# A change to a kernel

A Trainium2 kernel in raw Bass. Each change is traced through the code before it is run; then its result is given, and at the end why.

## The inputs

From the reference program:

~~~python
kernel_name = 'mk_prb_d1_jaxref_r4_a6d52a'
~~~

The reference program's inputs, by name, type and shape:

~~~text
L0_attn_x: float32 [1, 4096, 256]
L0_attn_Wq: float32 [256, 256]
L0_attn_bq: float32 [256]
L0_attn_Wk: float32 [256, 256]
L0_attn_bk: float32 [256]
L0_attn_Wv: float32 [256, 256]
L0_attn_bv: float32 [256]
L0_attn_Wo: float32 [256, 256]
L0_attn_bo: float32 [256]
L0_attn_gamma: float32 [256]
L0_attn_beta: float32 [256]
L0_attn_W1: float32 [256, 1024]
L0_attn_b1: float32 [1024]
L0_attn_W2: float32 [1024, 256]
L0_attn_b2: float32 [256]
L0_ffn_gate_w: float32 [8, 256]
L0_ffn_gate_b: float32 [8]
L0_ffn_up_w: float32 [8, 816, 256]
L0_ffn_up_b: float32 [8, 816]
L0_ffn_gp_w: float32 [8, 816, 256]
L0_ffn_gp_b: float32 [8, 816]
L0_ffn_down_w: float32 [8, 256, 816]
L0_ffn_down_b: float32 [8, 256]
~~~

## The kernel

This version passes the check below. Parts that the changes do not touch are left out, as marked.

~~~python
import concourse.bass as bass
from concourse import mybir
from collections import namedtuple
from contextlib import ExitStack
import numpy as np
F32, F32R = mybir.dt.float32, mybir.dt.float32r
I32, U32 = mybir.dt.int32, mybir.dt.uint32
ALU, ACT, AX = mybir.AluOpType, mybir.ActivationFunctionType, mybir.AxisListType
ds = bass.ds
P = 128
S, D, H, DH, WIN = 4096, 256, 8, 32, 64
KC = D // P
# ... lines 13 to 16 left out
GT = 4
# ... lines 18 to 28 left out
NB = (2 * S - E) // BT + E
# ... lines 30 to 44 left out
C_ID, C_TRI, C_ONE, C_REV, C_TOK, C_BLK = 0, P, 2 * P, 3 * P, 3 * P + E, 3 * P + E + NT
C_EPS = C_BLK + NB
# ... lines 47 to 77 left out
LEADING, OPENING, CLOSING, TRAILING = Turn("lead", 0, 0), Turn("first", 0, 0), Turn("last", NG - 1, NG - 2), Turn("tail", NG, NG - 1)
# ... lines 79 to 87 left out
def m_use(name, turn):
    n = SEGMENTS[turn.seg].index(name)
    return n % 2, uses_before(turn, lambda uses: len(uses) // 2) + n // 2
# ... lines 91 to 95 left out
PAIRS = 4
# ... lines 97 to 101 left out
def program(nc, x, wq, wk, wv, wo, w1, w2, gate, rows, cols, gu_rec, dw_rec, bi_rec, const, out):
# ... lines 103 to 105 left out
    with ExitStack() as ctx:
        def sems(names):
            return [ctx.enter_context(nc.semaphore(n)) for n in names.split()]
# ... lines 109 to 113 left out
        bank = [ctx.enter_context(nc.psum_tensor(f"bank{i}", [P, 512], F32)) for i in range(8)]
        s_bank, t_bank, m_bank = bank[0:PAIRS], bank[4:6], bank[6:8]
# ... lines 116 to 118 left out
        ident, eps = cst[:, C_ID:C_ID + P], cst[:, C_EPS:C_EPS + 1]
# ... lines 120 to 144 left out
        wide_share = tile("wide_share", [2, D])
        least, total, share = (tile(n, [2, KC, PAIRS]) for n in ("least", "total", "share"))
# ... lines 147 to 165 left out
        pt = tile("pt", [PAIRS, 4, P])
        shares = tile("shares", [2, D])
        ot = tile("ot", [KC, P])
        x2 = tile("x2", [GT, D])
        xb = tile("xb", [GT, D])
        st2, mv2, sd2, rs2 = tile("st2", [GT, 6]), tile("mv2", [GT, 2]), tile("sd2", [GT]), tile("rs2", [GT])
        x2t_h, x2t_l = (tile(n, [KC, GN], F32R) for n in ("x2t_h", "x2t_l"))
        h1 = tile("h1", [2, GN])
        h_h, h_l = (tile(n, [FC1, GN], F32R) for n in ("h_h", "h_l"))
        second.close()
        dense.close()
        third, tile = phase()
        raw_gu = tile("raw_gu", [2, GUW])
        xr = tile("xr", [2, 2, REC])
        raw_dw = tile("raw_dw", [2, DWW])
        bias = tile("bias", [2, BIW])
        assert 2 * GUW <= 3 * 2 * KC * D + WT * D + 2 * KC * WN
        gu_s = tile("gu_s", [2, 2, GUW], F32R)
        dw_s = tile("dw_s", [2, 2, DWW], F32R)
        ht = tile("ht", [2, 2, FCH, BT], F32R)
        xt_h, xt_l = (tile(n, [2, KC, BT], F32R) for n in ("xt_h", "xt_l"))
        gs, hf = (tile(n, [4, BT]) for n in ("gs", "hf"))
        ys = tile("ys", [2, 2, D])
        dest = tile("dest", [4], U32)
        wgt = tile("wgt", [2, 2])
        third.close()
        fourth, tile = phase()
        yg = tile("yg", [YB, 2, GT, D])
        fourth.close()
        const_loaded, small_loaded, zrec_ready, xs_filled, pads_filled = sems("const_loaded small_loaded zrec_ready xs_filled pads_filled")
        wraw_loaded = sems("wraw_loaded_0 wraw_loaded_1")
        wraw_hi, wraw_split = sems("wraw_hi wraw_split")
        xg_loaded = sems("xg_loaded_0 xg_loaded_1 xg_loaded_2 xg_loaded_3")
        xt_stored = sems("xt_stored_0 xt_stored_1 xt_stored_2 xt_stored_3")
        stats6, stats_ready, sd_ready, rstd_ready, shift_ready, xn_ready = sems("stats6 stats_ready sd_ready rstd_ready shift_ready xn_ready")
        xt_full, xt_copied, gate_zero, gate_full, lt_copied, logits_full = sems("xt_full xt_copied gate_zero gate_full lt_copied logits_full")
        route, route_exp, slots_ready, counts_kept, starts_ready, slot_step = sems("route route_exp slots_ready counts_kept starts_ready slot_step")
        staged, = sems("staged")
        scattered = sems("scattered_0 scattered_1")
        win_loaded, xw_hi, xw_split, xres_loaded = sems("win_loaded xw_hi xw_split xres_loaded")
        m_full, m_free = sems("m_full_0 m_full_1"), sems("m_free_0 m_free_1")
        m_hi, = sems("m_hi")
# ... lines 208 to 214 stand in the diff
        gu_loaded, dw_loaded, bi_loaded, xr_loaded = (sems(f"{n}_0 {n}_1") for n in ("gu_loaded", "dw_loaded", "bi_loaded", "xr_loaded"))
        gu_hi, gu_hi_act, gu_split, dw_hi, dw_split, dw_split_pool = sems("gu_hi gu_hi_act gu_split dw_hi dw_split dw_split_pool")
        ct_full, ct_hi, ct_split = sems("ct_full ct_hi ct_split")
        gu_full, gs_ready, z_ready, hf_ready, hhi_ready, h_split, pad_high = sems("gu_full gs_ready z_ready hf_ready hhi_ready h_split pad_high")
        y_full, y_ready, y_kept = sems("y_full y_ready y_kept")
        y_sent = sems("y_sent_0 y_sent_1")
        yg_loaded = sems("yg_loaded_0 yg_loaded_1 yg_loaded_2 yg_loaded_3")
        sum_1, sum_2, out_stored = sems("sum_1 sum_2 out_stored")
        x_g = x.rearrange("(g t p) d -> g p t d", t=GT, p=P)
        out_g = out.rearrange("(g t p) d -> g p t d", t=GT, p=P)
        DENSE = [(wq, wq_s, KC, D), (wk, wk_s, KC, D), (wv, wv_s, KC, D), (w1, w1_s, KC, F1), (w2, w2_s, FC1, D)]
        passed = dict(zip((mybir.EngineType.SP, mybir.EngineType.Pool, mybir.EngineType.DVE), sems("passed_sp passed_pool passed_dve")))
        def one(ap):
            return ap.rearrange("p o d -> p (o d)")
        def spread(ap, shape):
            return ap.rearrange("p (n o) -> p n o", o=1).to_broadcast(shape)
        def across(ap, shape):
            return ap.rearrange("p (o n) -> p o n", o=1).to_broadcast(shape)
        def wait_first_done(eng):
            for stored in xt_stored:
                eng.wait_ge(stored, 16 * (NG // GH))
            eng.wait_ge(xn_ready, NT)
            eng.wait_ge(logits_full, 2)
            eng.wait_ge(wraw_split, len(DENSE))
        def wait_dense_done(eng):
            b, n = m_use("Y3", TRAILING)
            eng.wait_ge(m_free[b], n + 1)
            for k in range(2):
                eng.wait_ge(scattered[k], 16 * NT)
        def ring(c):
            return c % 3 if c < FCH - 1 else 3
        def before(b, c):
            n = FCH * b + (c - 2 if 3 <= c < FCH - 1 else c - 3 if c < 3 else 0)
            return None if isinstance(b, int) and n <= 0 else n
        def settle(eng):
            eng.sem_inc(passed[eng.engine])
        def through(b, p, n):
            return (b - p) * (n // 2) + n
        def blocks_of(eng, body):
            body(0, 0)
            body(1, 1)
# ... lines 256 to 268 left out
        def _(sp):
# ... lines 270 to 347 left out
            def turn(at):
                b, n = m_use("Y3", at)
# ... lines 350 to 360 left out
            b, n = m_use("V4", Turn("mid", NG - 2, NG - 3))
# ... lines 362 to 366 left out
            b, n = m_use("O3", CLOSING)
# ... lines 368 to 408 left out
        def _(pool):
            def load_dense(n):
                src, _, chunks, width = DENSE[n]
# ... lines 412 to 426 left out
            for n, (_, dst, chunks, width) in enumerate(DENSE):
# ... lines 428 to 445 left out
            b, n = m_use("V4", LEADING)
# ... lines 447 to 454 left out
            for n in range(5):
                dst, ahead = other[n % 2], 1 << n
                follow(nc.gpsimd.tensor_tensor(dst[:, ahead:NT, :], src[:, ahead:NT, :], src[:, 0:NT - ahead, :], ALU.add))
                follow(nc.gpsimd.tensor_copy(dst[:, 0:ahead, :], src[:, 0:ahead, :]))
# ... lines 459 to 549 left out
        def _(act):
# ... lines 551 to 558 left out
            def copy_group(g):
                act.wait_ge(xt_full, g + 1)
                if g >= GH:
                    act.wait_ge(gate_full, 1)
                    act.wait_ge(xt_stored[g % GH], 16)
                for k in range(KC):
                    nc.scalar.activation(xt[:, g % GH, k, :], bank[2 * (g % 2) + k][:, :], ACT.Copy).then_inc(xt_copied, 1)
            def copy_logits(h):
                act.wait_ge(gate_full, h + 1)
                nc.scalar.activation(lt[:, h, :], bank[4 + h][:, :], ACT.Copy).then_inc(lt_copied, 1)
            act.wait_ge(const_loaded, 16)
            sqrt_group(0)
            for g in range(NG):
                if g + 1 < NG:
                    sqrt_group(g + 1)
                normalise_group(g)
                if g >= 1:
                    copy_group(g - 1)
                if g == GH + 2:
                    copy_logits(0)
            copy_group(NG - 1)
            copy_logits(1)
            def full(name, at):
                b, n = m_use(name, at)
                act.wait_ge(m_full[b], n + 1)
                return m_bank[b]
            def q_copy(at, c):
                b, _ = m_use(f"Q{c}", at)
                bk = full(f"Q{c}", at)
                nc.scalar.activation(q[:, c, :], bk[:, :], ACT.Identity, bias=nbq[:, c:c + 1], scale=-SCALE).then_inc(m_free[b], 1)
            def v_copy(at, j):
                b, n = m_use(f"V{j}", at)
                bk = full(f"V{j}", at)
                nc.scalar.activation(v[:, j, :, :], bk[:, 0:D].rearrange("p (h d) -> p h d", d=DH), ACT.Copy).then_inc(m_free[b], 1)
            def v_front(at):
                b, n = m_use("V1", at)
                act.wait_ge(m_full[b], n + 1)
                nc.scalar.activation(v[:, 0, :, :], v[:, GT, :, :], ACT.Copy).then_inc(v_kept, 1)
            def probs(at, j, r):
                n = tile_at(at, j)
                act.wait_ge(masked, n * H + (2 * r + 2))
                for c in range(KC):
                    h = r + 4 * c
                    nc.scalar.activation(sm[:, j % 2, h, :], sm[:, j % 2, h, :], ACT.Exp, bias=least[:, j % 2, c, r:r + 1], scale=-1.0,
# ... lines 603 to 614 stand in the diff
                    nc.scalar.activation(x2t_h[:, :, n * BT:(n + 1) * BT], bk[:, :].rearrange("p (k c) -> p k c", k=KC), ACT.Copy).then_inc(m_hi, 1)
            def gelu(at):
                for c in range(FC1):
                    bk = full(f"F{c}", at)
                    b, n = m_use(f"F{c}", at)
                    if c >= 2:
                        act.wait_ge(gelu_split, at.g * FC1 + (c - 1))
                    nc.scalar.activation(h1[:, c % 2, :], bk[:, :], ACT.Gelu, bias=col[:, 4 + c:5 + c]).then_inc(m_free[b], 1)
                    act.wait_ge(m_free[b], n + 1)
                    nc.scalar.activation(h_h[:, c, :], h1[:, c % 2, :], ACT.Copy).then_inc(gelu_hi, 1)
            act.wait_ge(small_loaded, 16 * SMALL)
            nc.scalar.activation(nbq[:, :], col[:, 0:KC], ACT.Copy, scale=-SCALE).then_inc(nbq_ready, 1)
            act.wait_ge(nbq_ready, 1)
            for c in range(KC):
# ... lines 629 to 663 stand in the diff
                        nc.scalar.activation(r1[6][:, :], r1[5][:, :], ACT.Exp).then_inc(route_exp, 1)
                if more:
                    act.wait_ge(v_kept, g + 1)
                    v_copy(at, 4)
                act.wait_ge(ln_stats, g * GT + GT)
                nc.scalar.activation(sd2[:, :], mv2[:, :, 1], ACT.Sqrt, bias=eps).then_inc(ln_sd, 1)
                x2_hi(at)
                gelu(at)
            turns_of(act, turn)
            wait_dense_done(act)
            def rows_hi(b, p):
                act.wait_ge(ct_full, b + 1)
                nc.scalar.activation(xt_h[:, p], bank[4][:, :].rearrange("p (k c) -> p k c", k=KC), ACT.Copy).then_inc(ct_hi, 1)
            def gate_bias(b, p, c):
                act.wait_ge(gu_full, b * FCH + (c + 1))
                if c < FCH - 1:
                    nc.scalar.activation(gs[:, ring(c), :], bank[ring(c)][:, 0:BT], ACT.Identity, bias=bias[:, p, c:c + 1]).then_inc(gs_ready, 1)
                else:
                    nc.scalar.activation(gs[WIN:WIN + FR, 3, :], bank[3][0:FR, 0:BT], ACT.Identity, bias=bias[0:FR, p, c:c + 1]).then_inc(gs_ready, 1)
            def silu(b, p, c):
                m = P if c < FCH - 1 else FR
                act.wait_ge(z_ready, b * FCH + (c + 1))
                nc.scalar.activation(hf[0:m, ring(c), :], hf[0:m, ring(c), :], ACT.Silu).then_inc(hf_ready, 1)
                if c == 0 and (not isinstance(b, int) or b >= 2):
                    act.wait_ge(y_full, b - 1)
                act.wait_ge(hf_ready, b * FCH + (c + 1))
                nc.scalar.activation(ht[0:m, p, 0, c, :], hf[0:m, ring(c), :], ACT.Copy).then_inc(hhi_ready, 1)
            def gu_high(b, p, c):
                if c == FCH - GA:
                    act.wait_ge(gu_loaded[p], through(b, p, 16))
                    if not isinstance(b, int) or b >= 2:
                        act.wait_ge(gu_full, (b - 1) * FCH)
                nc.scalar.activation(gu_s[:, p, 0, gu_cols(c)], raw_gu[:, p, gu_cols(c)], ACT.Copy).then_inc(gu_hi_act, 1)
            def dw_high(b, p):
                act.wait_ge(dw_loaded[p], through(b, p, 48))
                if not isinstance(b, int) or b >= 2:
                    act.wait_ge(y_full, b - 1)
                for cs in (slice(0, DV * D), slice(DV * D, DWW)):
                    nc.scalar.activation(dw_s[:, p, 0, cs], raw_dw[:, p, cs], ACT.Copy).then_inc(dw_hi, 1)
            def body(b, p):
                act.wait_ge(bi_loaded[p], through(b, p, 16))
                more = not isinstance(b, int) or b < NB - 1
                for c in range(FCH + 1):
# ... lines 707 to 710 left out
                    if c == ROWS_AT and more:
                        rows_hi(b + 1, 1 - p)
                if more:
# ... lines 714 to 722 left out
        def _(dve):
# ... lines 724 to 783 left out
            def keep_counts(at):
                for n, part in enumerate((rt[3], rt[5])):
                    bk, free = full(f"C{n}", at)
                    nc.vector.tensor_copy(part[:, :, :], bk[:, 0:NT * E].rearrange("p (t e) -> p t e", e=E)).then_inc(free, 1)
                for n in range(2):
                    b, use = m_use(f"C{n}", at)
                    dve.wait_ge(m_free[b], use + 1)
                dve.sem_inc(counts_kept, 1)
            def route_starts():
# ... lines 793 to 797 left out
                for n in range(3):
                    dst, ahead = r8[1 + n], 1 << n
                    link(nc.vector.tensor_tensor(dst[:, ahead:E], src[:, ahead:E], src[:, 0:E - ahead], ALU.add))
                    link(nc.vector.tensor_copy(dst[:, 0:ahead], src[:, 0:ahead]))
# ... lines 802 to 807 left out
                link(nc.vector.tensor_scalar(rbs[0:1, :], rbs[0:1, :], float(E - 1), None, ALU.min))
                link(nc.vector.tensor_copy(new[0:1, :], cst[0:1, C_ONE:C_ONE + NB]))
                link(nc.vector.tensor_tensor(new[0:1, 2:NB], rbs[0:1, 2:NB], rbs[0:1, 0:NB - 2], ALU.not_equal))
                link(nc.vector.tensor_copy(blk_e[0:1, NB:2 * NB], new[0:1, :]))
                nc.vector.tensor_copy(blk_e[0:1, 0:NB], rbs[0:1, :]).then_inc(slots_ready, 1)
            def full(name, at):
                b, n = m_use(name, at)
                dve.wait_ge(m_full[b], n + 1)
                if name.startswith(HI):
                    dve.wait_ge(m_hi, hi_use(name, at) + 1)
                return m_bank[b], m_free[b]
            def k_lead(n):
                c, half = n // 2, n % 2
                bk, free = full(f"K{n}", LEADING)
                nc.vector.tensor_scalar(k[:, c, half * WN // 2:(half + 1) * WN // 2], bk[:, 0:WN // 2], col[:, 2 + c:3 + c], None, ALU.add).then_inc(free, 1)
            def k_front(at):
                full("K0", at)
                nc.vector.tensor_copy(k[:, :, 0:P], k[:, :, GN:WN]).then_inc(k_kept, 1)
                dve.wait_ge(k_kept, at.g + 1)
            def k_copy(at, c):
                bk, free = full(f"K{c}", at)
                nc.vector.tensor_scalar(k[:, c, P:WN], bk[:, :], col[:, 2 + c:3 + c], None, ALU.add).then_inc(free, 1)
            def add_bv(at):
                bk, free = full("BO", at)
                nc.vector.tensor_tensor(bo_b, bk[:, 0:D], bo_b, ALU.add).then_inc(free, 1)
                b, n = m_use("BO", at)
                dve.wait_ge(free, n + 1)
                dve.sem_inc(bo_ready, 1)
            def masked_min(at, j, pairs, mask):
                dve.wait_ge(s_full, tile_at(at, j) + 1)
                settle(dve)
                for r in pairs:
                    for c in range(KC):
                        h = r + 4 * c
                        nc.vector.tensor_tensor_reduce(out=sm[:, j % 2, h, :], in0=s_bank[r][:, c * 2 * P:(c + 1) * 2 * P], in1=mask, scale=1.0,
                                                       scalar=3e38, op0=ALU.add, op1=ALU.min, accum_out=least[:, j % 2, c, r:r + 1]).then_inc(masked, 1)
            def share_of(at, j):
                n = tile_at(at, j)
                dve.wait_ge(probs_ready, n * H + H)
                nc.vector.reciprocal(share[:, j % 2], total[:, j % 2]).then_inc(share_kept, 1)
                dve.wait_ge(share_kept, n + 1)
# ... lines 849 to 860 stand in the diff
                dve.wait_ge(xb_ready, at.g * GT + GT)
                nc.vector.tensor_tensor(x2[:, j, :], bk[:, 0:D], xb[:, j, :], ALU.add).then_inc(free, 1)
            def attention_stats(at, j):
                n = at.g * GT + (j + 1)
                b, use = m_use(f"A{j}", at)
                dve.wait_ge(m_free[b], use + 1)
                nc.vector.bn_stats(st2[:, j, :], x2[:, j, :]).then_inc(ln6, 1)
                dve.wait_ge(ln6, n)
                settle(dve)
                nc.vector.bn_aggr(mv2[:, j, :], st2[:, j, :]).then_inc(ln_stats, 1)
                dve.wait_ge(ln_stats, n)
                nc.vector.scalar_tensor_tensor(x2[:, j, :], x2[:, j, :], mv2[:, j, 0:1], gam_b, ALU.subtract, ALU.mult).then_inc(scaled, 1)
            def layernorm_scale(g):
                dve.wait_ge(ln_sd, g + 1)
                nc.vector.reciprocal(rs2[:, :], sd2[:, :]).then_inc(ln_rstd, 1)
                dve.wait_ge(ln_rstd, g + 1)
                dve.wait_ge(scaled, g * GT + GT)
            def layernorm(g, j):
                nc.vector.scalar_tensor_tensor(x2[:, j, :], x2[:, j, :], rs2[:, j:j + 1], bet_b, ALU.mult, ALU.add).then_inc(x2_ready, 1)
            def x2_lo(at, n):
                bk, free = full(f"X{n}", at)
                cs = slice(n * BT, (n + 1) * BT)
                nc.vector.tensor_tensor(x2t_l[:, :, cs], bk[:, :].rearrange("p (k c) -> p k c", k=KC), x2t_h[:, :, cs].bitcast(F32), ALU.subtract).then_inc(free, 1)
            def gelu_lo(g, c):
                dve.wait_ge(gelu_hi, g * FC1 + (c + 1))
                nc.vector.tensor_tensor(h_l[:, c, :], h1[:, c % 2, :], h_h[:, c, :].bitcast(F32), ALU.subtract).then_inc(gelu_split, 1)
            def dense_sum(at, j):
                if j == 0:
                    for k in range(2):
                        dve.wait_ge(scattered[k], at.f * (16 * GT) + 16 * GT)
                dve.wait_ge(x2_summed, at.f * GT + (j + 1))
                bk, free = full(f"Y{j}", at)
                nc.vector.tensor_tensor(one(xn[:, ds(at.f * GT + j, 1), :]), bk[:, 0:D], xres[:, j, :], ALU.add).then_inc(free, 1)
            dve.sem_inc(t_free[0], 1)
            dve.sem_inc(t_free[1], 1)
            for n in range(4):
                k_lead(n)
            route_first()
            masked_min(LEADING, GT, range(PAIRS), begin)
            add_bv(LEADING)
            def turn(at):
                g, more = at.g, at.seg != "last"
                for j in range(GT):
                    ahead = more or j < GT - 1
                    mask = end if at.seg == "last" and j == GT - 2 else mid
                    pt_copy(g, j)
                    if j == 0 and at.seg != "first":
                        gelu_lo(at.f, FC1 - 1)
                    if j:
# ... lines 910 to 918 stand in the diff
                    if j:
                        attention_stats(at, j - 1)
                    if j == 0 and at.seg == "first":
                        wait_first_done(dve)
                        route_second()
                    elif j == 1 and at.seg == "first":
                        keep_counts(at)
                    elif j == 0:
                        dense_sum(at, 0)
                        dense_sum(at, 1)
                    elif j == 1 and at.seg != "first":
                        dense_sum(at, 2)
                    normalise(at, j)
                    if more and j == 2:
                        k_copy(at, 1)
                    if at.seg == "first":
                        if j == 1:
                            route_starts()
                        elif j == 2:
                            route_weights()
                        elif j == 3:
                            route_blocks()
                if at.seg != "first":
                    dve.wait_ge(x2_summed, at.f * GT + GT)
                add_attention(at, GT - 1)
                attention_stats(at, GT - 1)
                layernorm_scale(g)
                for j in range(GT):
                    layernorm(g, j)
                if at.seg != "first":
                    dense_sum(at, GT - 1)
                x2_lo(at, 0)
                x2_lo(at, 1)
                for c in range(FC1 - 1):
                    gelu_lo(g, c)
            turns_of(dve, turn)
            gelu_lo(NG - 1, FC1 - 1)
            for j in range(GT):
                dense_sum(TRAILING, j)
            wait_dense_done(dve)
            for p in range(2):
# ... lines 960 to 998 left out
            def body(b, p):
                dve.wait_ge(bi_loaded[p], through(b, p, 16))
                more = not isinstance(b, int) or b < NB - 1
                for c in range(FCH):
                    if more and c < FCH - GA:
                        gu_high(b + 1, 1 - p, c)
                    up_times_gate(b, p, c)
                    if more and c < FCH - GA:
                        gu_low(b + 1, 1 - p, c)
                    if more and c == ROWS_AT:
                        rows_lo(b + 1, 1 - p)
                if more:
# ... lines 1011 to 1033 left out
        def _(pe):
# ... lines 1035 to 1039 left out
            def turn_group(g):
# ... lines 1041 to 1043 left out
                for k in range(KC):
                    for t in range(GT):
                        ins = nc.tensor.transpose(bank[2 * (g % 2) + k][:, t * P:(t + 1) * P], xn[:, g * GT + t, k * P:(k + 1) * P], ident)
# ... lines 1047 to 1053 left out
            def turn_logits(h):
                pe.wait_ge(lt_copied, h + 1)
                for t in range(GT):
                    ins = nc.tensor.transpose(bank[4 + h][:, t * P:(t + 1) * P], lt[:, h, t * P:(t + 1) * P], ident)
# ... lines 1058 to 1066 left out
            def take(name, at, after=()):
                b, n = m_use(name, at)
                for other in after:
                    bo, no = m_use(other, at)
                    if bo != b:
                        pe.wait_ge(m_free[bo], no + 1)
                if not isinstance(n, int) or n > 0:
                    pe.wait_ge(m_free[b], n)
                return m_bank[b], m_full[b]
            every = slice(None)
            def parts(w, k, cs):
                return [w[:, part, k, cs] for part in range(2)]
            def pair(h, l, *index):
                return [h[index], l[index]]
            def query(at, c):
                bk, full = take(f"Q{c}", at)
                for k in range(KC):
                    ins = passes(bk[:, :], parts(wq_s, k, slice(c * P, (c + 1) * P)), pair(xw_h, xw_l, every, k, slice(WIN, WIN + GN)), k == 0, k == KC - 1)
                ins.then_inc(full, 1)
            def keys_lead(n):
                c, half = n // 2, n % 2
                bk, full = take(f"K{n}", LEADING)
                for k in range(KC):
                    ins = passes(bk[:, 0:WN // 2], parts(wk_s, k, slice(c * P, (c + 1) * P)),
                                 pair(xw_h, xw_l, every, k, slice(half * WN // 2, (half + 1) * WN // 2)), k == 0, k == KC - 1)
                ins.then_inc(full, 1)
            def keys(at, c):
                bk, full = take(f"K{c}", at)
                for k in range(KC):
                    ins = passes(bk[:, :], parts(wk_s, k, slice(c * P, (c + 1) * P)), pair(xw_h, xw_l, every, k, slice(P, WN)), k == 0, k == KC - 1)
                ins.then_inc(full, 1)
            def values(at, j):
                bk, full = take(f"V{j}", at)
                for k in range(KC):
                    ins = passes(bk[:, 0:D], pair(xw_h, xw_l, every, k, slice(j * P, (j + 1) * P)), parts(wv_s, k, every), k == 0, k == KC - 1)
                ins.then_inc(full, 1)
            def scores(at, j):
                n = tile_at(at, j)
                if at.seg != "lead":
                    pe.wait_ge(masked, n * H)
                for c in range(KC):
                    for r in range(PAIRS):
                        rows = slice(r * DH, (r + 1) * DH)
                        ins = nc.tensor.matmul(s_bank[r][:, c * 2 * P:(c + 1) * 2 * P], q[rows, c, j % GT * P:(j % GT + 1) * P],
                                               k[rows, c, j % GT * P:(j % GT + 2) * P], start=True, stop=True)
                ins.then_inc(s_full, 1)
# ... lines 1113 to 1135 stand in the diff
                            ins = nc.tensor.matmul(bk[r * DH:(r + 1) * DH, c * P:(c + 1) * P], v[:, j + kb, r + 4 * c, :], pt[:, r, 2 * c + kb, :],
                                                   start=(kb == 0), stop=(kb == 1))
                ins.then_inc(full, 1)
            def out_project(at, j):
                bk, full = take(f"A{j}", at, (f"O{j}",))
                for k in range(KC):
                    ins = nc.tensor.matmul(bk[:, 0:D], ot[:, k, :], wo_s[:, k, :], start=(k == 0), stop=(k == KC - 1))
                ins.then_inc(full, 1)
            def turn_x2(at, n):
                bk, full = take(f"X{n}", at)
                for j in range(2 * n, 2 * n + 2):
                    pe.wait_ge(x2_ready, at.g * GT + (j + 1))
                    for k in range(KC):
                        ins = nc.tensor.transpose(bk[:, k * BT + (j % 2) * P:k * BT + (j % 2) * P + P], x2[:, j, k * P:(k + 1) * P], ident)
                ins.then_inc(full, 1)
            def widen(at):
                bk, full = take("F0", at)
                for n in range(2):
                    b, k = m_use(f"X{n}", at)
                    pe.wait_ge(m_free[b], k + 1)
                    cs = slice(n * BT, (n + 1) * BT)
                    for k in range(KC):
                        ins = passes(bk[:, cs], parts(w1_s, k, slice(0, P)), pair(x2t_h, x2t_l, every, k, cs), k == 0, k == KC - 1)
                ins.then_inc(full, 1)
                for c in range(1, FC1):
                    bk, full = take(f"F{c}", at)
                    for k in range(KC):
                        ins = passes(bk[:, :], parts(w1_s, k, slice(c * P, (c + 1) * P)), pair(x2t_h, x2t_l, every, k, every), k == 0, k == KC - 1)
                    ins.then_inc(full, 1)
            def narrow(at, j, chunks):
                for c in chunks:
                    if c == 0:
                        bk, full = take(f"Y{j}", at)
                    else:
                        b, _ = m_use(f"Y{j}", at)
                        bk, full = m_bank[b], m_full[b]
                    if j == 0:
                        pe.wait_ge(gelu_split, at.f * FC1 + (c + 1))
                    ins = passes(bk[:, 0:D], pair(h_h, h_l, every, c, slice(j * P, (j + 1) * P)), parts(w2_s, c, every), c == 0, c == FC1 - 1)
                if c == FC1 - 1:
                    ins.then_inc(full, 1)
            def counts(at):
                pe.wait_ge(route, ROUTE_PICKS)
                for n, ones in enumerate((C_TRI, C_ONE)):
                    bk, full = take(f"C{n}", at)
                    nc.tensor.matmul(bk[:, 0:NT * E], cst[:, ones:ones + P], rt[9][:, :, :].rearrange("p t e -> p (t e)"), start=True, stop=True).then_inc(full, 1)
            def project_bv(at):
                bk, full = take("BO", at)
                for k in range(KC):
                    bv = col[:, 2 * KC + FC1 + k:2 * KC + FC1 + k + 1].to_broadcast([P, P])
                    ins = nc.tensor.matmul(bk[:, 0:D], bv, wo_s[:, k, :], start=(k == 0), stop=(k == KC - 1))
                ins.then_inc(full, 1)
            pe.wait_ge(wraw_split, 3)
            pe.wait_ge(xw_split, 1)
            query(LEADING, 0)
            query(LEADING, 1)
            turn_logits(1)
            for n in range(4):
                keys_lead(n)
            values(LEADING, 0)
            values(LEADING, 1)
            for n in (2, 3):
                b, use = m_use(f"K{n}", LEADING)
                pe.wait_ge(m_free[b], use + 1)
            scores(LEADING, GT)
            for j in range(2, WT):
                values(LEADING, j)
            scores(OPENING, 1)
            project_bv(LEADING)
            for b in range(2):
                pe.wait_ge(m_free[b], len(LEAD) // 2)
            wait_first_done(pe)
            def turn(at):
                g, more = at.g, at.seg != "last"
                def fill(j, *chunks):
                    if at.seg != "first":
                        narrow(at, j, chunks)
                def begin_slot(j):
                    turn_probs(at, j, 0)
                    turn_probs(at, j, 1)
                    if j:
                        out_project(at, j - 1)
# ... lines 1218 to 1224 stand in the diff
                fill(1, *range(FC1))
                times_v(at, 0)
                scores(at, 2)
                begin_slot(1)
                if at.seg == "first":
                    counts(at)
                fill(2, 0, 1, 2, 3)
                half_slot(1)
                fill(2, 4, 5, 6, 7)
                times_v(at, 1)
                scores(at, 3)
                begin_slot(2)
                if more:
                    pe.wait_ge(xw_split, g + 2)
                    query(at, 0)
                half_slot(2)
                if more:
                    query(at, 1)
                    keys(at, 0)
                times_v(at, 2)
                if more:
                    keys(at, 1)
                    values(at, 1)
                    b, use = m_use("K1", at)
                    pe.wait_ge(m_free[b], use + 1)
                    scores(at, GT)
                begin_slot(3)
                if more:
                    values(at, 2)
                half_slot(3)
                times_v(at, 3)
                if more:
                    values(at, 3)
                out_project(at, 3)
                if more:
                    values(at, 4)
                fill(3, *range(FC1))
                turn_x2(at, 0)
                if more:
                    scores(at, GT + 1)
                turn_x2(at, 1)
                if at.seg == "first":
                    pe.wait_ge(slot_step, ROUTE_SLOTS)
                widen(at)
            turns_of(pe, turn)
            for j in range(GT):
                narrow(TRAILING, j, range(FC1))
            wait_dense_done(pe)
            def turn_rows(b, p):
                pe.wait_ge(xr_loaded[p], through(b, p, 16))
                pe.wait_ge(ct_split, b)
                for k in range(KC):
                    for t in range(2):
                        ins = nc.tensor.transpose(bank[4][:, k * BT + t * P:k * BT + (t + 1) * P], xr[:, p, t, k * P:(k + 1) * P], ident)
                ins.then_inc(ct_full, 1)
            def gate_up(b, p):
                pe.wait_ge(ct_split, b + 1)
                for c in range(FCH):
                    pe.wait_ge(gu_split, b * FCH + (c + 1))
                    n = before(b, c)
                    if n is not None:
                        pe.wait_ge(z_ready, n)
                    w = P if c < FCH - 1 else GRW
                    for part in range(2 if c < FCH - 1 else 1):
                        for k in range(KC):
                            o = c * GUC + (k * 2 * P + part * P if c < FCH - 1 else k * GRW)
                            ins = passes(bank[ring(c)][0:w, part * BT:(part + 1) * BT], [gu_s[:, p, i, o:o + w] for i in range(2)],
                                         [xt_h[:, p, k, :], xt_l[:, p, k, :]], k == 0, k == KC - 1)
                    ins.then_inc(gu_full, 1)
                    if c == ROWS_AT - 1 and (not isinstance(b, int) or b < NB - 1):
                        turn_rows(b + 1, 1 - p)
            def down(b, p):
                pe.wait_ge(dw_split, b * DV + DV)
                pe.wait_ge(dw_split_pool, b * (FCH - DV) + (FCH - DV))
# ... lines 1299 to 1362 left out
~~~

## The check

Each version is built for the chip and then run in the instruction-level simulator with its race detector on. The run must end, and the outputs must be finite and agree with the reference within bounds. A version can fail by a data race, a semaphore race, a deadlock, NaN or inf, wrong values, a read of memory that it has not written, or a refusal by the build. The simulator fills memory that was never written with NaN and refuses most reads of bytes that still belong to an earlier tile.

## Change 1, to the kernel above

~~~diff
--- before.py
+++ after.py
@@ -208,7 +208,7 @@
         s_full, masked = sems("s_full masked")
         t_full, t_free = sems("t_full_0 t_full_1"), sems("t_free_0 t_free_1")
         k_kept, v_kept = sems("k_kept v_kept")
-        nbq_ready, probs_ready, share_kept, share_ready = sems("nbq_ready probs_ready share_kept share_ready")
+        nbq_ready, probs_ready, share_kept, share_ready, share_turned, share_copied = sems("nbq_ready probs_ready share_kept share_ready share_turned share_copied")
         bo_ready, xb_ready, ln6, ln_stats, ln_sd, ln_rstd, scaled, x2_ready, x2_half, x2_summed = sems(
             "bo_ready xb_ready ln6 ln_stats ln_sd ln_rstd scaled x2_ready x2_half x2_summed")
         gelu_hi, gelu_split = sems("gelu_hi gelu_split")
@@ -603,12 +603,12 @@
                                          accum_out=total[:, j % 2, c, r:r + 1]).then_inc(probs_ready, 1)
             def pt_copy(g, j, r):
                 n = g * GT + j
-                act.wait_ge(t_full[r % 2], n * 3 + 2 if r == 2 else n * 2 + (r // 2 + 1))
+                act.wait_ge(t_full[r % 2], n * 2 + (r // 2 + 1))
                 nc.scalar.activation(pt[:, r].rearrange("p a n -> p (a n)"), t_bank[r % 2][:, :], ACT.Copy).then_inc(t_free[r % 2], 1)
-            def shares_copy(g, j):
-                n = g * GT + j
-                act.wait_ge(t_full[0], n * 3 + 3)
-                nc.scalar.activation(shares[:, j % 2, :], t_bank[0][:, 0:D], ACT.Copy).then_inc(t_free[0], 1)
+            def shares_copy(at, j):
+                b, _ = m_use(f"O{j}", at)
+                act.wait_ge(share_turned, at.g * GT + (j + 1))
+                nc.scalar.activation(shares[:, j % 2, :], m_bank[b][:, D:2 * D], ACT.Copy).then_inc(share_copied, 1)
             def x2_hi(at):
                 for n in range(2):
                     bk = full(f"X{n}", at)
@@ -629,35 +629,41 @@
                 q_copy(LEADING, c)
             for j in range(WT):
                 v_copy(LEADING, j)
-            for r in range(PAIRS):
+            for r in range(2):
                 probs(LEADING, GT, r)
             def turn(at):
                 g, more = at.g, at.seg != "last"
                 for j in range(GT):
-                    ahead = more or j < GT - 1
                     pt_copy(g, j, 1)
-                    if ahead:
+                    if j == 0:
+                        probs(at, 0, 2)
+                        probs(at, 0, 3)
+                    elif j < GT - 1:
                         probs(at, j + 1, 0)
+                    elif more:
+                        v_copy(at, 2)
                     pt_copy(g, j, 2)
                     if more and j == 2:
                         q_copy(at, 0)
-                    if ahead:
-                        probs(at, j + 1, 1)
+                    if j < GT - 1:
+                        probs(at, j + 1, 1 if j else 0)
                     pt_copy(g, j, 3)
                     if more and j == 2:
                         q_copy(at, 1)
-                    elif more and j == 3:
-                        v_copy(at, 2)
-                    if ahead:
-                        probs(at, j + 1, 2)
-                    shares_copy(g, j)
-                    if ahead:
+                    if j < GT - 1:
+                        probs(at, j + 1, 2 if j else 1)
+                    shares_copy(at, j)
+                    if j == 0:
+                        probs(at, 1, 2)
+                    if j < GT - 1:
                         probs(at, j + 1, 3)
+                    elif more:
+                        probs(at, GT, 0)
+                        v_copy(at, 3)
+                        probs(at, GT, 1)
                     if more and j == 2:
                         v_front(at)
                         v_copy(at, 1)
-                    elif more and j == 3:
-                        v_copy(at, 3)
                     if at.seg == "first" and j == 1:
                         act.wait_ge(route, ROUTE_EXP)
                         nc.scalar.activation(rt[8][:, :, :], rt[7][:, :, :], ACT.Exp).then_inc(route_exp, 1)
@@ -849,12 +855,12 @@
                 nc.vector.tensor_copy(wide_share[:, j % 2, :].rearrange("p (h d) -> p h d", d=DH),
                                       spread(share[:, j % 2].rearrange("p c r -> p (c r)"), [P, H, DH])).then_inc(share_ready, 1)
             def pt_copy(g, j):
-                dve.wait_ge(t_full[0], (g * GT + j) * 3 + 1)
+                dve.wait_ge(t_full[0], (g * GT + j) * 2 + 1)
                 nc.vector.tensor_copy(pt[:, 0].rearrange("p a n -> p (a n)"), t_bank[0][:, :]).then_inc(t_free[0], 1)
             def normalise(at, j):
                 n = at.g * GT + j
                 bk, free = full(f"O{j}", at)
-                dve.wait_ge(t_free[0], n * 3 + 4)
+                dve.wait_ge(share_copied, n + 1)
                 nc.vector.tensor_tensor(ot[:, :, :].rearrange("p k n -> p (k n)"), bk[:, 0:D], shares[:, j % 2, :], ALU.mult).then_inc(free, 1)
             def add_attention(at, j):
                 bk, free = full(f"A{j}", at)
@@ -910,9 +916,12 @@
                         add_attention(at, j - 1)
                     if ahead:
                         masked_min(at, j + 1, (0,), mask)
-                    share_of(at, j)
+                    if j:
+                        share_of(at, j)
                     if ahead:
                         masked_min(at, j + 1, (1, 2, 3), mask)
+                    if j == 0:
+                        share_of(at, j)
                     if more and j == 2:
                         k_front(at)
                         k_copy(at, 0)
@@ -1113,23 +1122,20 @@
             def turn_probs(at, j, r):
                 n = at.g * GT + j
                 pe.wait_ge(probs_ready, n * H + (2 * r + 2))
-                pe.wait_ge(t_free[r % 2], n * 2 + (r // 2 + 1) if r % 2 else n * 3 + (r // 2 + 1))
+                pe.wait_ge(t_free[r % 2], n * 2 + (r // 2 + 1))
                 for c in range(KC):
                     for kb in range(2):
                         ins = nc.tensor.transpose(t_bank[r % 2][:, (2 * c + kb) * P:(2 * c + kb + 1) * P], sm[:, j % 2, r + 4 * c, kb * P:(kb + 1) * P], ident)
                 ins.then_inc(t_full[r % 2], 1)
-            def turn_shares(at, j):
-                n = at.g * GT + j
-                pe.wait_ge(share_ready, n + 1)
-                pe.wait_ge(t_free[0], n * 3 + 3)
-                for c in range(KC):
-                    ins = nc.tensor.transpose(t_bank[0][:, c * P:(c + 1) * P], wide_share[:, j % 2, c * P:(c + 1) * P], ident)
-                ins.then_inc(t_full[0], 1)
             def times_v(at, j):
                 n = at.g * GT + j
                 bk, full = take(f"O{j}", at)
-                pe.wait_ge(t_free[0], n * 3 + 3)
-                pe.wait_ge(t_free[1], n * 2 + 3)
+                pe.wait_ge(share_ready, n + 1)
+                for c in range(KC):
+                    ins = nc.tensor.transpose(bk[:, D + c * P:D + (c + 1) * P], wide_share[:, j % 2, c * P:(c + 1) * P], ident)
+                ins.then_inc(share_turned, 1)
+                for free in t_free:
+                    pe.wait_ge(free, n * 2 + 3)
                 for c in range(KC):
                     for kb in range(2):
                         for r in range(PAIRS):
@@ -1218,7 +1224,6 @@
                 def half_slot(j):
                     turn_probs(at, j, 2)
                     turn_probs(at, j, 3)
-                    turn_shares(at, j)
                 begin_slot(0)
                 fill(0, *range(FC1))
                 half_slot(0)
~~~

### Trace

1. The hunks, in order.
- Semaphores `share_turned` and `share_copied` are added.
- ACT `pt_copy` drops the r == 2 special case, so `t_full[0]` now counts 2 per tile. `shares_copy` reads `m_bank[b][:, D:2 * D]` of the O{j} bank, waits `share_turned` and increments `share_copied`.
- The ACT turn schedule changes: the lead does only r = 0, 1 of tile 0; each turn does r = 2, 3 at j == 0; `v_copy(at, 2)`, `v_copy(at, 3)` and `probs(at, GT, 0..1)` move within j == 3.
- DVE `pt_copy` waits 2 per tile, and `normalise` waits `share_copied`.
- DVE `share_of` at j == 0 moves after `masked_min(1, 2, 3)`.
- PE `turn_probs` waits 2 per tile. `turn_shares` is removed, and its transposes move to the head of `times_v`, into columns 256..511 of the O bank. The waits on `t_free` become a loop.
- `half_slot` loses `turn_shares`.

2. Counts on the t banks. `t_free[0]` starts at 1 through `dve.sem_inc`. Each tile adds one from DVE `pt_copy` (r = 0) and one from ACT (r = 2), giving 2n + 3 after tile n. PE waits 2n + 1 for r = 0, 2n + 2 for r = 2 and 2n + 3 in `times_v`. For n = 0 that is 1, 2, 3; for n = 5 it is 11, 12, 13. `t_full[0]` reaches 2n + 1, then 2n + 2, matching DVE and ACT. Bank t1 has the same numbers. No count is off.

3. Can the first slot start? After the lead `probs_ready` is 4. PE `turn_probs(0, 0)` needs 2 and `turn_probs(0, 1)` needs 4. ACT `pt_copy(g, 0, 1)` follows, then `probs(at, 0, 2)` and `probs(at, 0, 3)` raise the count to 8. PE `half_slot(0)` needs 6 and 8. DVE does `pt_copy`, masks tile 1 (its scores come from `scores(OPENING, 1)`), then `share_of` needs 8. ACT's `probs(at, 1, 0)` needs mask counts that DVE supplies before waiting on anything that depends on it. PE reaches `times_v(0)`, needs `share_ready` 1, and increments `share_turned`; ACT passes `shares_copy`. There is no cycle. `tile_at` is left out, but its use for `LEADING, GT` and `at, 0` must name one tile, tile 0.

4. Middle turn. PE runs `fill(0)`, `half_slot(0)`, `fill(1)`, `times_v(0)`. The Y banks are freed by `dense_sum(at, 0)` and `(at, 1)` on DVE, after `share_of(at, 0)`, which needs `probs_ready` of tile 0 complete; ACT gives that just after its first `pt_copy`. ACT may sit in `shares_copy(0)` meanwhile, but PE needs nothing later from it: `pt_copy(g, 0, 3)` precedes it. Does the j == 0 order hold for monotone `probs_ready`? Tile 0 r = 2, 3 then tile 1 r = 0, 1, 2, 3: yes.

5. Slot 3. `v_copy(at, 2)` sits before `pt_copy(g, 3, 2)`. PE issues `values(at, 2)` after `begin_slot(3)` and before `half_slot(3)`, so V2 becomes full first. v[2] was last read by `times_v(at, 2)`, earlier on PE. `v_copy(at, 3)` waits V3, issued after `times_v(3)`. `probs(at, GT, 0)` needs `masked_min(at, 4, ...)`, done by DVE in its j == 3 from scores issued before `begin_slot(3)`. In the last turn `more` is false and these vanish; `ahead` on DVE is false too. The waits resolve. `SEGMENTS` is left out, so the exact bank parity of each name is not visible.

6. Buffers. wide_share[:, j % 2] is rewritten by `share_of` of tile n + 2, which waits all probs of n + 2. The last of those follow `shares_copy` of n + 1 on ACT, itself after `share_turned` of n + 1 and so after tile n's transposes. shares[:, j % 2] is rewritten after `times_v(n + 2)`, behind `out_project(n)`, which needs `normalise(n)`. pt is reread only after new `t_full` increments, behind the previous `times_v`. All are ordered.

7. Written bits in the O bank. The transposes fill columns 256..511, and F32 transposes into an F32 bank are legal. The matmuls with `start=(kb == 0)` then clear bits over each written quadrant's whole bank, though not the data. For each c, kb = 0 starts and kb = 1 accumulates before the next c, so nothing is lost, and the share columns keep their values. No wrong sum arises.

8. Who holds the O bank when? In `times_v`:
`ins.then_inc(share_turned, 1)`, then `for free in t_free: pe.wait_ge(free, n * 2 + 3)`, then matmuls into `bk[r * DH:(r + 1) * DH, c * P:(c + 1) * P]`. ACT, on `share_turned`, reads `m_bank[b][:, D:2 * D]`, the same bank over all 128 partitions. Does any wait place that read before the matmuls? For n = 0 PE needs `t_free[0]` ≥ 3 and `t_free[1]` ≥ 3. The last of these comes from ACT `pt_copy(g, 0, 3)`. ACT's order is `pt_copy(g, 0, 3)`, `probs(at, 1, 1)`, `shares_copy(at, 0)`. The t_free increments thus precede the share read, and nothing PE waits on comes after it. `share_copied` is waited only by DVE `normalise`. In the other direction, ACT waits `share_turned`, not `m_full`, so the read is not placed behind the matmuls either.

9. Does disjointness by column save it? PE writes columns 0..255 and ACT reads 256..511, all within one 2 KiB bank, across all four quadrants. The Trainium skill's PSUM page says a TensorE write and a ScalarE read on one bank and quadrant collide even at disjoint columns, with an error and corrupted reads, and asks for guarding by bank rather than address. Formerly the shares went to `t_bank[0]`, and the next PE write there waited `t_free[0]`, which `shares_copy` raised. That guard left with the removed block. The pattern repeats for every tile: at j = 3, `pt_copy(g, 3, 3)` directly precedes `shares_copy`, so matmuls and read become ready together.

10. `normalise` reads the O bank on DVE after `m_full` and `share_copied`, so it overlaps neither. The prior user of the bank is released through `take`.

11. Weighing. No deadlock, count fault or wrong bits appear. The one finding is the unordered PE write and ACT read in the O bank, first met at tile 0 of the opening turn. Its bytes are disjoint, so a detector working only by bytes would let it by; a check by bank should report it. The forecast is a PSUM bank conflict.

Verdict before the run: it fails with a data race (chance of passing: 27 in 100).

### Result

The version failed with a data race.

~~~text
PsumBankConflict: PSUM bank conflict (core 0): PE WRITE(bank6) and the earlier Activation READ(bank6) both use PSUM bank 6, partitions 0-31, and nothing orders them: the earlier instruction is Activation instruction #82 and engine PE is only synchronized with Activation instructions through #79.
Prior Instruction I-1822 : ACT Activation wait:S[share_turned]>=1 out=[dt.float32@shares_set:[[512, 128], [1, 256]]] in=[dt.float32@bank6_set+256:[[512, 128], [1, 256]], 0, 1, 0] func=ActivationFunctionType.Copy  update:S[share_copied]++1
Current Instruction I-4254 :  PE Matmult wait:S[t_free_1]>=3 out=[dt.float32@bank6_set:[[512, 32], [1, 128]]] in=[dt.float32@pt_set:[[2048, 128], [1, 128]], dt.float32@v_set:[[1280, 128], [1, 32]]] start_tensor_calc=True stop_tensor_calc=False tile_size=(128, 32) tile_position=(0, 0) 
~~~

## Trying a fix

Step 8 found this fault. The message's Activation #82 is the `shares_copy` read of bank6 that raises `share_copied`; PE knows Activation only through #79, because `t_free_1 >= 3` precedes that read. The O-bank matmuls in `times_v` must wait for `share_copied`; `normalise` alone does.

~~~diff
--- before.py
+++ after.py
@@ -1135,4 +1135,5 @@
                     ins = nc.tensor.transpose(bk[:, D + c * P:D + (c + 1) * P], wide_share[:, j % 2, c * P:(c + 1) * P], ident)
                 ins.then_inc(share_turned, 1)
+                pe.wait_ge(share_copied, n + 1)
                 for free in t_free:
                     pe.wait_ge(free, n * 2 + 3)
~~~

ACT raises `share_copied` to n + 1 on finishing its bank read, so every matmul of the tile follows it. The new risk is a cycle. Before `shares_copy`, ACT needs masks of tile j + 1 at j < 3 and of tile 0 at j == 0, Q0 and Q1 at j == 2 and V2 at j == 3; PE issued their producers before `times_v(at, j)`. DVE needs nothing from those matmuls for the masks. The left-out bank order keeps some doubt, as does a fault hidden later. Chance of passing: 88 in 100.

The patched version passed the check.

The run confirms that waiting for `share_copied` removes the reported conflict and brings no deadlock or second fault in this check; the patched version was not run on a chip. The patch cures the fault and gives up the overlap of the share copy with the tile's matmuls. "must wait for `share_copied`" is too strong: `shares_copy` could instead wait for the O bank's `m_full`, a place no run tested.

## Why change 1 failed

The Trainium skill's PSUM page applies the collision rule by bank and 32-partition quadrant, so disjoint columns do not separate a TensorE write from a ScalarE read. Before the change, the shares stood in `t_bank[0]`, and the next tile's `turn_probs` waited there for `t_free[0]`, which `shares_copy` raised. By that page, overlapping accesses raise `PSUM_COLLISION` and mostly give the reader wrong data, so on a chip the copied shares could be wrong.

The trace in hindsight. The forecast of a failure was right. Steps 8 and 9 decided it, and both hold.

Step 6 is false in one place. It says shares is "rewritten after `times_v(n + 2)`". `shares_copy` waits only for `share_turned` at n + 3, which in the failing version is raised inside that call before its matmuls; the ordering through `out_project(n)` still holds.

Step 3 rested on the unprinted `tile_at`, and step 5 left bank parity open because `SEGMENTS` is left out. The message settles the doubt in step 11: the detector reports the conflict by bank despite disjoint columns.

To carry over. When a result moves into unused columns of a PSUM bank that TensorE writes again, look for an order, direct or through other engines, that keeps the other engine's read apart from the PE writes to the same bank and quadrants; disjoint columns do not replace it, and a semaphore waited on only by a third engine supplies it only if the PE write in turn waits for that engine.
